# A change to a kernel

A Trainium2 kernel in Tile for eight cores. Each change is traced through the code before it is run; then its result is given, and at the end why.

## The inputs

From the reference program:

~~~python
kernel_name = 'mk_xattn_ffn_d2_seqx_r8_54e696'
~~~

The reference program's inputs, by name, type and shape, before any split over the cores:

~~~text
x: bfloat16 [32, 128, 128]
ctx_1024: bfloat16 [32, 128, 128]
L0_xattn_w_q: bfloat16 [128, 128]
L0_xattn_b_q: bfloat16 [128]
L0_xattn_w_k: bfloat16 [128, 128]
L0_xattn_b_k: bfloat16 [128]
L0_xattn_w_v: bfloat16 [128, 128]
L0_xattn_b_v: bfloat16 [128]
L0_xattn_w_o: bfloat16 [128, 128]
L0_xattn_b_o: bfloat16 [128]
L0_ffn_gate_w: bfloat16 [8, 128]
L0_ffn_expert_w: bfloat16 [8, 128, 128]
L1_xattn_Wq: bfloat16 [128, 128]
L1_xattn_bq: bfloat16 [128]
L1_xattn_Wk: bfloat16 [128, 128]
L1_xattn_bk: bfloat16 [128]
L1_xattn_Wv: bfloat16 [128, 128]
L1_xattn_bv: bfloat16 [128]
L1_xattn_Wo: bfloat16 [128, 128]
L1_xattn_bo: bfloat16 [128]
L1_ffn_router_w: bfloat16 [128, 8]
L1_ffn_gate_proj: bfloat16 [8, 128, 352]
L1_ffn_up_proj: bfloat16 [8, 128, 352]
L1_ffn_down_proj: bfloat16 [8, 352, 128]
~~~

## The kernel

This version passes the check below.

~~~python
import heapq
import numpy as np
import concourse.bass as bass
import concourse.tile as tile
from concourse import mybir
BF = mybir.dt.bfloat16
FH = mybir.dt.float16
F32 = mybir.dt.float32
U32 = mybir.dt.uint32
ACTF = mybir.ActivationFunctionType
ALU = mybir.AluOpType
PSUM = bass.MemoryType.PSUM
NB = 4
P = 128
H = 16
DH = 8
E = 8
F = 352
SCALE = float(1.0 / np.sqrt(8.0))
def input_shard_spec():
    ax = ("core_a", "core_b", "hbm")
    return {"x": (ax, None, None), "ctx_1024": (ax, None, None)}
def kernel(tc, ins, outs):
    nc = tc.nc
    out = outs[0]
    x_d, ctx_d = ins["x"], ins["ctx_1024"]
    hm = ((np.arange(P)[:, None] // DH) % 4 == np.arange(4)[None, :]).astype(np.float32)
    cst_d = nc.inline_tensor(np.concatenate([hm, np.tile(np.arange(8, dtype=np.float32), (P, 1))], axis=1), "c_f32")
    with (
        tc.tile_pool(name="const", bufs=1) as cp,
        tc.tile_pool(name="work", bufs=4) as wp,
        tc.tile_pool(name="ps", bufs=8, space=PSUM) as ps,
    ):
        def gen(shape, dt=F32):
            return ps.tile(shape, dt, name="g", tag="g")
        def wk(shape, dt, name, bufs=None):
            if bufs is None:
                return wp.tile(shape, dt, name=name, tag=name)
            return wp.tile(shape, dt, name=name, tag=name, bufs=bufs)
        cx = cp.tile([P, NB, P], BF, name="cx")
        nc.scalar.dma_start(out=cx[:], in_=ctx_d.rearrange("b t d -> t b d"))
        xb = cp.tile([P, NB, P], BF, name="xb")
        nc.sync.dma_start(out=xb[:], in_=x_d.rearrange("b t d -> t b d"))
        w0 = cp.tile([P, 4, P], BF, name="w0")
        names0 = ["L0_xattn_w_q", "L0_xattn_w_k", "L0_xattn_w_v", "L0_xattn_w_o"]
        nc.scalar.dma_start(out=w0[:, 1, :], in_=ins[names0[1]][:, :])
        cst = cp.tile([P, 12], F32, name="cst")
        nc.sync.dma_start(out=cst[:], in_=cst_d[:])
        hmask = cst[:, 0:4]
        iota8 = cst[:, 4:12]
        nc.sync.dma_start(out=w0[:, 0, :], in_=ins[names0[0]][:, :])
        nc.sync.dma_start(out=w0[:, 2, :], in_=ins[names0[2]][:, :])
        nc.sync.dma_start(out=w0[:, 3, :], in_=ins[names0[3]][:, :])
        bo = cp.tile([P, 2, P], BF, name="bo")
        nc.sync.dma_start(out=bo[:, 0, :], in_=ins["L0_xattn_b_o"][:].partition_broadcast(P))
        gw = cp.tile([E, P], BF, name="gw")
        nc.sync.dma_start(out=gw[:], in_=ins["L0_ffn_gate_w"][:, :])
        ew = cp.tile([P, E, P], BF, name="ew")
        nc.sync.dma_start(out=ew[:], in_=ins["L0_ffn_expert_w"].rearrange("e f h -> f e h"))
        w1 = cp.tile([P, 4, P], BF, name="w1")
        for i, n in enumerate(["L1_xattn_Wq", "L1_xattn_Wk", "L1_xattn_Wv", "L1_xattn_Wo"]):
            nc.sync.dma_start(out=w1[:, i, :], in_=ins[n][:, :])
        nc.sync.dma_start(out=bo[:, 1, :], in_=ins["L1_xattn_bo"][:].partition_broadcast(P))
        rw = cp.tile([P, E], BF, name="rw")
        nc.sync.dma_start(out=rw[:], in_=ins["L1_ffn_router_w"][:, :])
        wg = cp.tile([P, E * F + 32], BF, name="wg")
        wu = cp.tile([P, E * F + 32], BF, name="wu")
        nc.sync.dma_start(out=wg[:, :E * F].rearrange("d (e f) -> d e f", e=E),
                          in_=ins["L1_ffn_gate_proj"].rearrange("e d f -> d e f"))
        nc.sync.dma_start(out=wu[:, :E * F].rearrange("d (e f) -> d e f", e=E),
                          in_=ins["L1_ffn_up_proj"].rearrange("e d f -> d e f"))
        wd = cp.tile([P, E, 3, P], BF, name="wd")
        dn = ins["L1_ffn_down_proj"]
        nc.sync.dma_start(out=wd[:, :, 0, :], in_=dn[:, 0:128, :].rearrange("e f d -> f e d"))
        nc.sync.dma_start(out=wd[:, :, 1, :], in_=dn[:, 128:256, :].rearrange("e f d -> f e d"))
        nc.sync.dma_start(out=wd[:96, :, 2, :], in_=dn[:, 256:352, :].rearrange("e f d -> f e d"))
        with tc.manual_schedule(engines={mybir.EngineType.PE, mybir.EngineType.Activation, mybir.EngineType.DVE, mybir.EngineType.Pool}):
            zero = cp.tile([P, 512], BF, name="zero")
            idb = cp.tile([P, P], BF, name="idb")
            idh = cp.tile([P, P], FH, name="idh")
            mhalf = cp.tile([P, NB], F32, name="mhalf")
            pb = cp.tile([P, 4], BF, name="pb")
            pbf = cp.tile([P, 4], F32, name="pbf")
            nc.vector.memset(zero[:], 0.0)
            nc.vector.memset(idb[:], 1.0)
            nc.vector.memset(mhalf[:], -0.5)
            nc.gpsimd.affine_select(out=idb[:], in_=idb[:], pattern=[[-1, P]], compare_op=ALU.is_equal, fill=0.0,
                                    base=0, channel_multiplier=1)
            for i, n in enumerate(["L0_xattn_b_q", "L0_xattn_b_v", "L1_xattn_bq", "L1_xattn_bv"]):
                nc.gpsimd.dma_start(out=pb[:, i:i + 1], in_=ins[n][:].unsqueeze(1))
            nc.vector.tensor_copy(idh[:], idb[:])
            warm = gen([P, 512])
            for _ in range(7):
                nc.tensor.matmul(warm[:], lhsT=zero[:, 0:P], rhs=zero[:], start=True, stop=True)
            cxT = cp.tile([P, NB, P], BF, name="cxT")
            w0T = cp.tile([P, 4, P], BF, name="w0T")
            W = [[w0T[:, i, :] for i in range(4)], [w1[:, i, :] for i in range(4)]]
            xn0 = cp.tile([P, NB, P], FH, name="xn0")
            xnT = cp.tile([P, NB, P], FH, name="xnT")
            mv0 = cp.tile([P, NB, 2], F32, name="mv0")
            rs0 = cp.tile([P, NB], F32, name="rs0")
            KT, V = [None] * 2, [None] * 2
            KT[0] = cp.tile([P, 4, NB * P], FH, name="ktm0")
            KT[1] = cp.tile([P, 4, NB * P], FH, name="ktm1")
            V[0] = cp.tile([P, NB, H, DH + 1], FH, name="v0")
            V[1] = cp.tile([P, NB, H, DH + 1], FH, name="v1")
            def stats0(b):
                st = wk([P, 6], F32, "st")
                nc.vector.bn_stats(out=st[:], in_=xb[:, b, :])
                nc.vector.bn_aggr(out=mv0[:, b, :], in_=st[:])
            def rstd0(b0, b1):
                nc.vector.tensor_scalar(rs0[:, b0:b1], mv0[:, b0:b1, 1], 1e-5, None, ALU.add)
                nc.gpsimd.tensor_tensor(rs0[:, b0:b1], rs0[:, b0:b1], mhalf[:, b0:b1], ALU.pow)
            def norm0(b):
                nc.vector.tensor_scalar(xn0[:, b, :], xb[:, b, :], mv0[:, b, 0:1], rs0[:, b:b + 1], ALU.subtract, ALU.mult)
            def transposed(src_aps, ident, dt):
                tp = gen([P, len(src_aps), P], dt)
                for i, s in enumerate(src_aps):
                    nc.tensor.transpose(tp[:, i, :], s, ident)
                return tp
            stats0(0)
            rstd0(0, 1)
            t_cx = transposed([cx[:, b, :] for b in range(NB)], idb[:], BF)
            nc.scalar.copy(cxT[:], t_cx[:])
            t_wk = transposed([w0[:, 1, :]], idb[:], BF)
            nc.vector.tensor_copy(w0T[:, 1:2, :], t_wk[:])
            t_wq = transposed([w0[:, 0, :]], idb[:], BF)
            nc.vector.tensor_copy(w0T[:, 0:1, :], t_wq[:])
            g_k = gen([P, NB * P])
            nc.tensor.matmul(g_k[:], lhsT=W[0][1], rhs=cxT[:].rearrange("p b t -> p (b t)"), start=True, stop=True)
            norm0(0)
            t_x0 = transposed([xn0[:, 0, :]], idh[:], FH)
            for j in range(2):
                nc.scalar.mul(KT[0][:, j, :], g_k[:], hmask[:, j:j + 1])
            for j in range(2, 4):
                nc.vector.tensor_scalar(KT[0][:, j, :], g_k[:], hmask[:, j:j + 1], None, ALU.mult)
                if j == 2:
                    nc.vector.tensor_copy(xnT[:, 0:1, :], t_x0[:])
            nc.gpsimd.tensor_copy(pbf[:, 0:2], pb[:, 0:2])
            for b in range(1, NB):
                stats0(b)
            rstd0(1, 4)
            t_wv = transposed([w0[:, 2, :]], idb[:], BF)
            nc.scalar.copy(w0T[:, 2:3, :], t_wv[:])
            t_wo = transposed([w0[:, 3, :]], idb[:], BF)
            def setup1():
                yield "P", 0.1
                nc.gpsimd.memset(V[0][:, :, :, DH:DH + 1], 1.0)
                g = gen([P, NB, H, DH])
                for b in range(NB):
                    nc.tensor.matmul(g[:, b, :, :].rearrange("p h d -> p (h d)"), lhsT=cxT[:, b, :], rhs=W[0][2],
                                     start=True, stop=True)
                for b in range(1, NB):
                    norm0(b)
                yield "V", 0.7
                t_x = transposed([xn0[:, b, :] for b in range(1, NB)], idh[:], FH)
                yield "P", 0.3
                nc.vector.tensor_copy(xnT[:, 1:NB, :], t_x[:])
                yield "V", 0.3
                nc.vector.tensor_copy(V[0][:, :, :, 0:DH], g[:])
                yield "V", 0.6
                nc.scalar.copy(w0T[:, 3:4, :], t_wo[:])
                yield "A", 0.2
            ewT = cp.tile([P, E, P], BF, name="ewT")
            gwT = cp.tile([P, E], BF, name="gwT")
            cmask = cp.tile([P, P], BF, name="cmask")
            def setup2():
                yield None, 2.0
                tp = gen([P, E], BF)
                nc.tensor.transpose(tp[:], gw[:], idb[:E, :E])
                nc.vector.tensor_copy(gwT[:], tp[:])
                nc.gpsimd.memset(cmask[:], 0.0)
                nc.gpsimd.affine_select(out=cmask[:], in_=cmask[:], pattern=[[1, P]], compare_op=ALU.is_ge, fill=-30000.0,
                                        base=0, channel_multiplier=-1)
                nc.gpsimd.tensor_copy(pbf[:, 2:4], pb[:, 2:4])
                nc.gpsimd.memset(wg[:, E * F:], 0.0)
                nc.gpsimd.memset(wu[:, E * F:], 0.0)
                yield "G", 1.0
                for k in range(2):
                    tp = gen([P, 4, P], BF)
                    for i in range(4):
                        nc.tensor.transpose(tp[:, i, :], ew[:, 4 * k + i, :], idb[:])
                    yield "P", 0.45
                    nc.vector.tensor_copy(ewT[:, 4 * k:4 * k + 4, :], tp[:])
                    yield "V", 0.33
                kt = cp.tile([P, NB * P], FH, name="kt1")
                g = gen([P, NB * P])
                nc.tensor.matmul(g[:], lhsT=W[1][1], rhs=cxT[:].rearrange("p b t -> p (b t)"), start=True, stop=True)
                yield "P", 0.43
                nc.scalar.copy(kt[:], g[:])
                yield "A", 0.48
                for j in range(4):
                    nc.vector.tensor_scalar(KT[1][:, j, :], kt[:], hmask[:, j:j + 1], None, ALU.mult)
                    yield "V", 0.26
                nc.gpsimd.memset(V[1][:, :, :, DH:DH + 1], 1.0)
                g = gen([P, NB, H, DH])
                for b in range(NB):
                    nc.tensor.matmul(g[:, b, :, :].rearrange("p h d -> p (h d)"), lhsT=cxT[:, b, :], rhs=W[1][2],
                                     start=True, stop=True)
                yield "P", 0.43
                nc.scalar.copy(V[1][:, :, :, 0:DH], g[:])
                yield "A", 0.48
            def layernorm(src, dst):
                st = wk([P, 6], F32, "st")
                nc.vector.bn_stats(out=st[:], in_=src)
                mv = wk([P, 2], F32, "mv")
                yield "V", 0.2
                nc.vector.bn_aggr(out=mv[:], in_=st[:])
                yield "V", 0.08
                rs = wk([P, 1], F32, "rs")
                nc.gpsimd.tensor_scalar(rs[:], mv[:, 1:2], 1e-5, None, ALU.add)
                nc.gpsimd.tensor_tensor(rs[:], rs[:], mhalf[:, 0:1], ALU.pow)
                yield "G", 0.78
                nc.vector.tensor_scalar(dst, src, mv[:, 0:1], rs[:], ALU.subtract, ALU.mult)
                yield "V", 0.3
            def attention(l, b, xT):
                q = gen([P, P])
                nc.tensor.matmul(q[:], lhsT=W[l][0], rhs=xT, start=True, stop=True)
                yield "P", 0.11
                qT = wk([P, P], FH, "qT")
                nc.vector.tensor_scalar(qT[:], q[:], pbf[:, 2 * l:2 * l + 1], None, ALU.add)
                yield "V", 0.26
                pr = wk([P, H, P], BF, "pr")
                for hf in range(2):
                    ss = []
                    for k in range(2):
                        s = gen([P, 4, P])
                        if l == 1:
                            nc.tensor.matmul(s[:], lhsT=idb[:], rhs=cmask[:].unsqueeze(1).broadcast_to([P, 4, P]),
                                             start=True, stop=False, skip_group_check=True)
                        ss.append(s)
                    for j in range(4):
                        for k in range(2):
                            r = slice(64 * hf + 32 * k, 64 * hf + 32 * k + 32)
                            nc.tensor.matmul(ss[k][:, j, :], lhsT=KT[l][r, j, b * P:(b + 1) * P], rhs=qT[r, :],
                                             start=(l == 0), stop=True, skip_group_check=True)
                    yield "P", 0.6 + 0.6 * l
                    for k in range(2):
                        g4 = 2 * hf + k
                        nc.scalar.activation(pr[:, 4 * g4:4 * g4 + 4, :], ss[k][:], ACTF.Exp, scale=SCALE)
                        yield "A", 0.48
                o = gen([P, H, DH + 1])
                for h in range(H):
                    nc.tensor.matmul(o[:, h, :], lhsT=pr[:, h, :], rhs=V[l][:, b, h, :], start=True, stop=True)
                yield "P", 0.43
                rc = wk([P, H], F32, "rc")
                nc.vector.reciprocal(rc[:], o[:, :, DH])
                on = wk([P, H, DH], FH, "on")
                nc.vector.tensor_tensor(on[:], o[:, :, 0:DH], rc[:].unsqueeze(2).broadcast_to([P, H, DH]), ALU.mult)
                yield "V", 0.5
                tp = gen([P, P], FH)
                nc.tensor.transpose(tp[:], on[:].rearrange("p h d -> p (h d)"), idh[:])
                yield "P", 0.11
                oT = wk([P, P], FH, "oT")
                nc.vector.tensor_scalar(oT[:], tp[:], pbf[:, 2 * l + 1:2 * l + 2], None, ALU.add)
                yield "V", 0.2
                y = gen([P, P])
                nc.tensor.matmul(y[:], lhsT=idb[:], rhs=bo[:, l, :], start=True, stop=False)
                if l == 0:
                    nc.tensor.matmul(y[:], lhsT=idb[:], rhs=xb[:, b, :], start=False, stop=False)
                nc.tensor.matmul(y[:], lhsT=oT[:], rhs=W[l][3], start=False, stop=True)
                yield "P", 0.33
                return y
            def transpose1(src, dst):
                tp = gen([P, P], FH)
                nc.tensor.transpose(tp[:], src, idh[:])
                yield "P", 0.11
                nc.scalar.copy(dst, tp[:])
                yield "A", 0.16
            def spread(w8, xn, dst):
                dg = wk([P, E, P], FH, "dg")
                for k in range(2):
                    nc.gpsimd.affine_select(out=dg[:, 4 * k:4 * k + 4, :], in_=w8[:, 4 * k:4 * k + 4].unsqueeze(2).broadcast_to([P, 4, P]),
                                            pattern=[[0, 4], [-1, P]], compare_op=ALU.is_equal, fill=0.0, base=0, channel_multiplier=1)
                yield "G", 1.16
                for k in range(2):
                    g = gen([P, 4, P])
                    nc.tensor.matmul(g[:].rearrange("p e t -> p (e t)"), lhsT=xn,
                                     rhs=dg[:, 4 * k:4 * k + 4, :].rearrange("p e t -> p (e t)"), start=True, stop=True)
                    yield "P", 0.43
                    if k == 0:
                        nc.scalar.copy(dst[:, 4 * k:4 * k + 4, :], g[:])
                        yield "A", 0.48
                    else:
                        nc.vector.tensor_copy(dst[:, 4 * k:4 * k + 4, :], g[:])
                        yield "V", 0.6
            x3 = cp.tile([P, NB, P], F32, name="x3")
            x3nT = cp.tile([P, NB, P], FH, name="x3nT")
            xw = [cp.tile([P, E, 2, P], FH, name="xw%d" % i) for i in range(2)]
            fin = cp.tile([P, NB, P], BF, name="fin")
            state = {"exp": 0, "router": 0}
            def batch(b):
                y = yield from attention(0, b, xnT[:, b, :])
                x1 = wk([P, P], F32, "x1")
                nc.scalar.copy(x1[:], y[:])
                xn = wk([P, P], FH, "xn")
                yield from layernorm(y[:], xn[:])
                xT = wk([P, P], FH, "xT")
                yield from transpose1(xn[:], xT[:])
                gs = gen([P, E])
                nc.tensor.matmul(gs[:], lhsT=xT[:], rhs=gwT[:], start=True, stop=True)
                yield "P", 0.05
                m8 = wk([P, 8], F32, "m8")
                nc.vector.max(out=m8[:], in_=gs[:])
                yield "V", 0.1
                i8 = wk([P, 8], U32, "i8")
                nc.vector.max_index(out=i8[:], in_max=m8[:], in_values=gs[:])
                yield "V", 0.1
                oh = wk([P, E], FH, "oh")
                nc.vector.tensor_tensor(oh[:], iota8, i8[:, 0:1].broadcast_to([P, E]), ALU.is_equal)
                yield "V", 0.1
                xe = wk([P, E, P], FH, "xe")
                yield from spread(oh[:], xn[:], xe)
                y = gen([P, P])
                nc.tensor.matmul(y[:], lhsT=xT[:], rhs=idh[:], start=True, stop=False)
                for e in range(E):
                    nc.tensor.matmul(y[:], lhsT=xe[:, e, :], rhs=ewT[:, e, :], start=False, stop=(e == E - 1))
                yield "P", 0.9
                x2 = wk([P, P], F32, "x2")
                nc.vector.tensor_tensor(x2[:], y[:], x1[:], ALU.add)
                yield "V", 0.2
                xn = wk([P, P], FH, "xn")
                yield from layernorm(x2[:], xn[:])
                xT = wk([P, P], FH, "xT")
                yield from transpose1(xn[:], xT[:])
                y = yield from attention(1, b, xT[:])
                nc.vector.tensor_tensor(x3[:, b, :], y[:], x2[:], ALU.add)
                yield "V", 0.2
                state["exp"] += 1
                xn = wk([P, P], FH, "xn")
                yield from layernorm(x3[:, b, :], xn[:])
                yield from transpose1(xn[:], x3nT[:, b, :])
                rs = gen([P, E])
                nc.tensor.matmul(rs[:], lhsT=x3nT[:, b, :], rhs=rw[:], start=True, stop=True)
                yield "P", 0.05
                m8 = wk([P, 8], F32, "m8")
                nc.vector.max(out=m8[:], in_=rs[:])
                yield "V", 0.1
                df = wk([P, 2], F32, "df")
                nc.vector.tensor_tensor(df[:, 0:1], m8[:, 0:1], m8[:, 1:2], ALU.subtract)
                nc.scalar.activation(df[:, 1:2], df[:, 0:1], ACTF.Tanh, scale=0.5)
                i8 = wk([P, 8], U32, "i8")
                nc.vector.max_index(out=i8[:], in_max=m8[:], in_values=rs[:])
                yield "V", 0.15
                oh2 = wk([P, 2, E], F32, "oh2")
                nc.vector.tensor_tensor(oh2[:], iota8.unsqueeze(1).broadcast_to([P, 2, E]),
                                        i8[:, 0:2].unsqueeze(2).broadcast_to([P, 2, E]), ALU.is_equal)
                hd = wk([P, 2, E], F32, "hd")
                yield "V", 0.1
                nc.vector.tensor_tensor(hd[:, 0, :], oh2[:, 0, :], oh2[:, 1, :], ALU.subtract)
                nc.vector.tensor_tensor(hd[:, 1, :], oh2[:, 0, :], oh2[:, 1, :], ALU.add)
                yield "V", 0.2
                w8f = wk([P, E], F32, "w8f")
                nc.vector.scalar_tensor_tensor(w8f[:], hd[:, 0, :], df[:, 1:2], hd[:, 1, :], ALU.mult, ALU.add)
                yield "V", 0.1
                w8 = wk([P, E], FH, "w8")
                nc.vector.tensor_scalar(w8[:], w8f[:], 0.5, None, ALU.mult)
                yield "V", 0.1
                yield from spread(w8[:], xn[:], xw[b // 2][:, :, b % 2, :])
                state["router"] += 1
            def moe(hf):
                while state["exp"] < NB or state["router"] < 2 * hf + 2:
                    yield None, 0.3
                xT = x3nT[:, 2 * hf:2 * hf + 2, :].rearrange("p b t -> p (b t)")
                pend = None
                y = None
                def down(u, hh):
                    for k in range(2):
                        e, i = divmod(2 * u + k, 3)
                        kk = 96 if i == 2 else 128
                        for t in range(2):
                            nc.tensor.matmul(y[:, t, :], lhsT=hh[:kk, k, 128 * t:128 * t + 128], rhs=wd[:kk, e, i, :],
                                             start=(u == 0 and k == 0 and t == 0), stop=(u == 11 and k == 1), skip_group_check=True)
                for u in range(12):
                    gp = gen([P, 2, 256])
                    for k in range(2):
                        e, i = divmod(2 * u + k, 3)
                        c = e * F + 128 * i
                        nc.tensor.matmul(gp[:, k, :], lhsT=wg[:, c:c + 128], rhs=xT, start=True, stop=True)
                    sg = wk([P, 2, 256], FH, "sg", 3)
                    nc.scalar.activation(sg[:], gp[:], ACTF.Silu)
                    up = gen([P, 2, 256])
                    for k in range(2):
                        e, i = divmod(2 * u + k, 3)
                        c = e * F + 128 * i
                        nc.tensor.matmul(up[:, k, :], lhsT=wu[:, c:c + 128],
                                         rhs=xw[hf][:, e, :, :].rearrange("p b t -> p (b t)"), start=True, stop=True)
                    yield "P", 0.55
                    hh = wk([P, 2, 256], FH, "hh", 4)
                    nc.vector.tensor_tensor(hh[:], up[:], sg[:], ALU.mult)
                    if pend is not None:
                        if y is None:
                            y = gen([P, 2, P])
                        down(*pend)
                        yield "P", 0.3
                    pend = (u, hh)
                down(*pend)
                nc.vector.tensor_tensor(fin[:, 2 * hf:2 * hf + 2, :], y[:], x3[:, 2 * hf:2 * hf + 2, :], ALU.add)
            free = {"P": 0.0, "A": 0.0, "V": 0.0, "G": 0.0, None: 0.0}
            heap = [(0.0, 8, setup1()), (0.0, 9, setup2())] + [(2.4 * b, b, batch(b)) for b in range(NB)] + [(1.0, 10, moe(0)), (1.0, 11, moe(1))]
            heapq.heapify(heap)
            while heap:
                t, k, gen_ = heapq.heappop(heap)
                try:
                    e, dt = next(gen_)
                except StopIteration:
                    continue
                if e == "P":
                    dt *= 0.6
                done = (t if e is None else max(t, free[e])) + dt
                free[e] = done
                heapq.heappush(heap, (done + 0.17, k, gen_))
        every = cp.tile([P, 8, NB * P], BF, name="every")
        with tc.collective(replica_groups=[list(range(8))], shared_outs=[every[:]], sems=1) as cc:
            (recv,) = cc.sems
            cc.remote_dma_broadcast_einops(every[:], fin[:].rearrange("p b d -> p (b d)"), remote_sem=recv, repeat="R p f -> S p R f")
            cc.wait_inc(recv, 16, acquire=[every[:]])
        nc.sync.dma_start(out=out.rearrange("(r b) t d -> t r b d", r=8),
                          in_=every[:].rearrange("p r (b d) -> p r b d", b=NB))
~~~

## The check

Each version is built for the chip and then run in the instruction-level simulator with its race detector on. The run must end, and the outputs must be finite and agree with the reference within bounds. A version can fail by a data race, a semaphore race, a deadlock, NaN or inf, wrong values, a read of memory that it has not written, or a refusal by the build. The simulator fills memory that was never written with NaN and refuses most reads of bytes that still belong to an earlier tile. Tile gives a tile its slot at its first write; tiles of one tag take their slots in the order in which the code first writes them, while other ready work may be reordered; a deadlock over slots is found when the kernel is built.

## Change 1, to the kernel above

~~~diff
--- before.py
+++ after.py
@@ -216,13 +216,17 @@
             def attention(l, b, xT):
                 q = gen([P, P])
                 nc.tensor.matmul(q[:], lhsT=W[l][0], rhs=xT, start=True, stop=True)
-                yield "P", 0.11
+                yield "P", 0.06
                 qT = wk([P, P], FH, "qT")
-                nc.vector.tensor_scalar(qT[:], q[:], pbf[:, 2 * l:2 * l + 1], None, ALU.add)
-                yield "V", 0.26
+                if l == 0:
+                    nc.vector.tensor_scalar(qT[:], q[:], pbf[:, 2 * l:2 * l + 1], None, ALU.add)
+                    yield "V", 0.26
+                else:
+                    nc.scalar.activation(qT[:], q[:], ACTF.Identity, bias=pbf[:, 2 * l:2 * l + 1])
+                    yield "A", 0.25
                 pr = wk([P, H, P], BF, "pr")
+                ss = []
                 for hf in range(2):
-                    ss = []
                     for k in range(2):
                         s = gen([P, 4, P])
                         if l == 1:
@@ -232,17 +236,18 @@
                     for j in range(4):
                         for k in range(2):
                             r = slice(64 * hf + 32 * k, 64 * hf + 32 * k + 32)
-                            nc.tensor.matmul(ss[k][:, j, :], lhsT=KT[l][r, j, b * P:(b + 1) * P], rhs=qT[r, :],
+                            nc.tensor.matmul(ss[2 * hf + k][:, j, :], lhsT=KT[l][r, j, b * P:(b + 1) * P], rhs=qT[r, :],
                                              start=(l == 0), stop=True, skip_group_check=True)
-                    yield "P", 0.6 + 0.6 * l
-                    for k in range(2):
-                        g4 = 2 * hf + k
-                        nc.scalar.activation(pr[:, 4 * g4:4 * g4 + 4, :], ss[k][:], ACTF.Exp, scale=SCALE)
-                        yield "A", 0.48
-                o = gen([P, H, DH + 1])
-                for h in range(H):
-                    nc.tensor.matmul(o[:, h, :], lhsT=pr[:, h, :], rhs=V[l][:, b, h, :], start=True, stop=True)
-                yield "P", 0.43
+                    yield ("P", 0.4 + 0.5 * l) if hf == 0 else ("P", 0.4 + 0.5 * l, "bg")
+                o = None
+                for g4 in range(4):
+                    nc.scalar.activation(pr[:, 4 * g4:4 * g4 + 4, :], ss[g4][:], ACTF.Exp, scale=SCALE)
+                    yield ("A", 0.48, "run") if g4 < 3 else ("A", 0.48)
+                    if o is None:
+                        o = gen([P, H, DH + 1])
+                    for h in range(4 * g4, 4 * g4 + 4):
+                        nc.tensor.matmul(o[:, h, :], lhsT=pr[:, h, :], rhs=V[l][:, b, h, :], start=True, stop=True)
+                    yield ("P", 0.12) if g4 == 3 else ("P", 0.12, "bg")
                 rc = wk([P, H], F32, "rc")
                 nc.vector.reciprocal(rc[:], o[:, :, DH])
                 on = wk([P, H, DH], FH, "on")
@@ -250,40 +255,34 @@
                 yield "V", 0.5
                 tp = gen([P, P], FH)
                 nc.tensor.transpose(tp[:], on[:].rearrange("p h d -> p (h d)"), idh[:])
-                yield "P", 0.11
-                oT = wk([P, P], FH, "oT")
-                nc.vector.tensor_scalar(oT[:], tp[:], pbf[:, 2 * l + 1:2 * l + 2], None, ALU.add)
-                yield "V", 0.2
                 y = gen([P, P])
                 nc.tensor.matmul(y[:], lhsT=idb[:], rhs=bo[:, l, :], start=True, stop=False)
                 if l == 0:
                     nc.tensor.matmul(y[:], lhsT=idb[:], rhs=xb[:, b, :], start=False, stop=False)
+                yield "P", 0.18
+                oT = wk([P, P], FH, "oT")
+                if l == 0:
+                    nc.vector.tensor_scalar(oT[:], tp[:], pbf[:, 2 * l + 1:2 * l + 2], None, ALU.add)
+                    yield "V", 0.2
+                else:
+                    nc.scalar.activation(oT[:], tp[:], ACTF.Identity, bias=pbf[:, 2 * l + 1:2 * l + 2])
+                    yield "A", 0.25
                 nc.tensor.matmul(y[:], lhsT=oT[:], rhs=W[l][3], start=False, stop=True)
-                yield "P", 0.33
+                yield "P", 0.06
                 return y
             def transpose1(src, dst):
                 tp = gen([P, P], FH)
                 nc.tensor.transpose(tp[:], src, idh[:])
-                yield "P", 0.11
+                yield "P", 0.06
                 nc.scalar.copy(dst, tp[:])
                 yield "A", 0.16
-            def spread(w8, xn, dst):
+            def diagonals(w8):
                 dg = wk([P, E, P], FH, "dg")
                 for k in range(2):
                     nc.gpsimd.affine_select(out=dg[:, 4 * k:4 * k + 4, :], in_=w8[:, 4 * k:4 * k + 4].unsqueeze(2).broadcast_to([P, 4, P]),
                                             pattern=[[0, 4], [-1, P]], compare_op=ALU.is_equal, fill=0.0, base=0, channel_multiplier=1)
-                yield "G", 1.16
-                for k in range(2):
-                    g = gen([P, 4, P])
-                    nc.tensor.matmul(g[:].rearrange("p e t -> p (e t)"), lhsT=xn,
-                                     rhs=dg[:, 4 * k:4 * k + 4, :].rearrange("p e t -> p (e t)"), start=True, stop=True)
-                    yield "P", 0.43
-                    if k == 0:
-                        nc.scalar.copy(dst[:, 4 * k:4 * k + 4, :], g[:])
-                        yield "A", 0.48
-                    else:
-                        nc.vector.tensor_copy(dst[:, 4 * k:4 * k + 4, :], g[:])
-                        yield "V", 0.6
+                    yield ("G", 0.58, "run") if k == 0 else ("G", 0.58)
+                return dg
             x3 = cp.tile([P, NB, P], F32, name="x3")
             x3nT = cp.tile([P, NB, P], FH, name="x3nT")
             xw = [cp.tile([P, E, 2, P], FH, name="xw%d" % i) for i in range(2)]
@@ -293,6 +292,7 @@
                 y = yield from attention(0, b, xnT[:, b, :])
                 x1 = wk([P, P], F32, "x1")
                 nc.scalar.copy(x1[:], y[:])
+                yield "A", 0.16, "bg"
                 xn = wk([P, P], FH, "xn")
                 yield from layernorm(y[:], xn[:])
                 xT = wk([P, P], FH, "xT")
@@ -302,20 +302,31 @@
                 yield "P", 0.05
                 m8 = wk([P, 8], F32, "m8")
                 nc.vector.max(out=m8[:], in_=gs[:])
-                yield "V", 0.1
+                yield "V", 0.08
                 i8 = wk([P, 8], U32, "i8")
                 nc.vector.max_index(out=i8[:], in_max=m8[:], in_values=gs[:])
-                yield "V", 0.1
+                ys = wk([P, E, P], FH, "xe")
+                yv = []
+                for k in range(2):
+                    g = gen([P, 4, P])
+                    nc.tensor.matmul(g[:].rearrange("p e t -> p (e t)"), lhsT=xT[:],
+                                     rhs=ewT[:, 4 * k:4 * k + 4, :].rearrange("p e t -> p (e t)"), start=True, stop=True)
+                    yv.append(g)
+                yield "P", 0.43, "bg"
+                yield "V", 0.08
                 oh = wk([P, E], FH, "oh")
                 nc.vector.tensor_tensor(oh[:], iota8, i8[:, 0:1].broadcast_to([P, E]), ALU.is_equal)
-                yield "V", 0.1
-                xe = wk([P, E, P], FH, "xe")
-                yield from spread(oh[:], xn[:], xe)
+                yield "V", 0.08
+                nc.scalar.copy(ys[:, 0:4, :], yv[0][:])
+                yield "A", 0.48, "bg"
+                nc.vector.tensor_copy(ys[:, 4:8, :], yv[1][:])
+                yield "V", 0.6, "bg"
+                dg = yield from diagonals(oh[:])
                 y = gen([P, P])
-                nc.tensor.matmul(y[:], lhsT=xT[:], rhs=idh[:], start=True, stop=False)
+                nc.tensor.matmul(y[:], lhsT=idh[:], rhs=xn[:], start=True, stop=False)
                 for e in range(E):
-                    nc.tensor.matmul(y[:], lhsT=xe[:, e, :], rhs=ewT[:, e, :], start=False, stop=(e == E - 1))
-                yield "P", 0.9
+                    nc.tensor.matmul(y[:], lhsT=dg[:, e, :], rhs=ys[:, e, :], start=False, stop=(e == E - 1))
+                yield "P", 0.5
                 x2 = wk([P, P], F32, "x2")
                 nc.vector.tensor_tensor(x2[:], y[:], x1[:], ALU.add)
                 yield "V", 0.2
@@ -335,28 +346,40 @@
                 yield "P", 0.05
                 m8 = wk([P, 8], F32, "m8")
                 nc.vector.max(out=m8[:], in_=rs[:])
-                yield "V", 0.1
+                yield "V", 0.08
+                i8 = wk([P, 8], U32, "i8")
+                nc.vector.max_index(out=i8[:], in_max=m8[:], in_values=rs[:])
                 df = wk([P, 2], F32, "df")
                 nc.vector.tensor_tensor(df[:, 0:1], m8[:, 0:1], m8[:, 1:2], ALU.subtract)
+                yield "V", 0.2
                 nc.scalar.activation(df[:, 1:2], df[:, 0:1], ACTF.Tanh, scale=0.5)
-                i8 = wk([P, 8], U32, "i8")
-                nc.vector.max_index(out=i8[:], in_max=m8[:], in_values=rs[:])
-                yield "V", 0.15
+                yield "A", 0.1, "bg"
                 oh2 = wk([P, 2, E], F32, "oh2")
                 nc.vector.tensor_tensor(oh2[:], iota8.unsqueeze(1).broadcast_to([P, 2, E]),
                                         i8[:, 0:2].unsqueeze(2).broadcast_to([P, 2, E]), ALU.is_equal)
                 hd = wk([P, 2, E], F32, "hd")
+                nc.gpsimd.tensor_tensor(hd[:, 0, :], oh2[:, 0, :], oh2[:, 1, :], ALU.subtract)
+                nc.gpsimd.tensor_tensor(hd[:, 1, :], oh2[:, 0, :], oh2[:, 1, :], ALU.add)
                 yield "V", 0.1
-                nc.vector.tensor_tensor(hd[:, 0, :], oh2[:, 0, :], oh2[:, 1, :], ALU.subtract)
-                nc.vector.tensor_tensor(hd[:, 1, :], oh2[:, 0, :], oh2[:, 1, :], ALU.add)
-                yield "V", 0.2
+                yield "G", 0.35
                 w8f = wk([P, E], F32, "w8f")
                 nc.vector.scalar_tensor_tensor(w8f[:], hd[:, 0, :], df[:, 1:2], hd[:, 1, :], ALU.mult, ALU.add)
-                yield "V", 0.1
                 w8 = wk([P, E], FH, "w8")
                 nc.vector.tensor_scalar(w8[:], w8f[:], 0.5, None, ALU.mult)
-                yield "V", 0.1
-                yield from spread(w8[:], xn[:], xw[b // 2][:, :, b % 2, :])
+                yield "V", 0.3
+                dg = yield from diagonals(w8[:])
+                for k in range(2):
+                    g = gen([P, 4, P])
+                    nc.tensor.matmul(g[:].rearrange("p e t -> p (e t)"), lhsT=xn[:],
+                                     rhs=dg[:, 4 * k:4 * k + 4, :].rearrange("p e t -> p (e t)"), start=True, stop=True)
+                    yield "P", 0.22
+                    dst = xw[b // 2][:, 4 * k:4 * k + 4, b % 2, :]
+                    if k == 0:
+                        nc.scalar.copy(dst, g[:])
+                        yield "A", 0.48, "bg"
+                    else:
+                        nc.vector.tensor_copy(dst, g[:])
+                        yield "V", 0.6
                 state["router"] += 1
             def moe(hf):
                 while state["exp"] < NB or state["router"] < 2 * hf + 2:
@@ -402,14 +425,12 @@
             while heap:
                 t, k, gen_ = heapq.heappop(heap)
                 try:
-                    e, dt = next(gen_)
+                    e, dt, *kind = next(gen_)
                 except StopIteration:
                     continue
-                if e == "P":
-                    dt *= 0.6
                 done = (t if e is None else max(t, free[e])) + dt
                 free[e] = done
-                heapq.heappush(heap, (done + 0.17, k, gen_))
+                heapq.heappush(heap, (t if kind == ["bg"] else done if kind == ["run"] else done + 0.17, k, gen_))
         every = cp.tile([P, 8, NB * P], BF, name="every")
         with tc.collective(replica_groups=[list(range(8))], shared_outs=[every[:]], sems=1) as cc:
             (recv,) = cc.sems
~~~

### Trace

1. Hunks in order.
- `attention`: q cost 0.11 to 0.06. For l==1, qT and oT move to `nc.scalar.activation(... Identity, bias=...)`. `ss` keeps four score tiles of tag "g". The second score yield is "bg". `o` is filled four heads at a time, after each Exp. The `y` bias matmuls move before oT.
- `spread` becomes `diagonals` (tile "dg", Pool only).
- `batch`: a yield after x1. Expert products `ys` (tag "xe") are computed before selection through `yv` (two "g" tiles). The final sum uses `dg` as lhsT.
- Router: hd moves to Pool, max_index moves earlier, and spreading is inlined into `xw`.
- Driver: the factor 0.6 on "P" goes. "bg" pushes at t, "run" at done, and other yields at done + 0.17.

2. The driver decides the order in which instructions are written, and under `manual_schedule` that order stands for PE, Activation, DVE and Pool. The cost numbers are therefore correctness-relevant: a read by one generator must be written after its producer in another. The shared tiles are `xnT`, `V[0]`, `ewT`, `gwT`, `pbf`, `KT[1]`, `V[1]`, `cmask` and `w0T[:,3]`.

3. First trips of the heap, with (time, key):
- (0, 0) batch 0: q, P 0.06. free P = 0.06, pushed at 0.23.
- (0, 8) setup1: stops at its first `yield "P", 0.1`. free P = 0.16, pushed at 0.33.
- (0, 9) setup2: None 2.0, pushed at 2.17.
- (0.23, 0): qT, V 0.26. free V = 0.49, pushed at 0.66.
- (0.33, 8): `memset(V[0][:, :, :, DH:DH + 1], 1.0)`, value matmuls into `g`, three norm0. V 0.7 runs from 0.49 to 1.19, pushed at 1.36.
- (0.66, 0): scores hf=0, P 0.4 to 1.06, pushed at 1.23.
- (1.23, 0): scores hf=1, "bg". free P = 1.63, pushed at 1.23.
- (1.23, 0) again: Exp g4=0, `("A", 0.48, "run")`, done 1.71, pushed at 1.71.
- (1.36, 8): `t_x` transposes, P 0.3 from 1.63 to 1.93, pushed at 2.10.
- (1.71, 0): `o = gen(...)` and the matmuls of heads 0 to 3.

The moe generators only poll in between.

4. Who has written what those matmuls read? They read `rhs=V[l][:, b, h, :]`, which is nine columns of `V[0][:, 0, h, :]`. Column DH was set by the memset at 0.33. Columns 0 to 7 come only from `nc.vector.tensor_copy(V[0][:, :, :, 0:DH], g[:])`. In setup1 that line stands two yields after `t_x`. At 2.10 setup1 writes the xnT copy and yields V 0.3, from 2.10 to 2.40, pushed at 2.57. Only at 2.57 does the V copy get written, so the read at 1.71 precedes it.

5. The following trips. After heads 0 to 3 the "bg" pushes batch 0 at 1.71. Exp g4=1 runs 1.71 to 2.19. At 2.19 heads 4 to 7 are written, still ahead of 2.57. Exp g4=2 then runs to 2.67, and heads 8 to 11 follow the copy. Eight of batch 0's sixteen heads thus read columns that nothing has written. Can Tile's dependency tracking rescue this? It orders accesses as they are traced: the later copy waits for the earlier matmuls (WAR), never the reverse. `V[0]` comes from pool `cp`, where it is the only tile of its name, so its data bytes still hold the simulator's NaN fill.

6. Cross-check with the passing code, to test the arithmetic. There hf=0 cost 0.36, its two Exps came before hf=1, and `o` came after all four. The first Exp was written at 1.196 and the second at 1.846, while setup1 resumed at 1.366, 1.716 and 2.186. The V copy was written at 2.186, before hf=1 and before `o`. The old order satisfied the dependency; the change moves `o` ahead of it.

7. Propagation. A matmul over t with NaN in rhs gives NaN in `o[:, h, 0:8]`, h = 0 to 7. Column 8 is finite, so `rc` is finite, and `on` is NaN for those heads. The transpose and the W_o product spread the NaN to every column of `y`, then through x1 to `fin` and the output.

8. Does a slot deadlock at build come earlier? At 1.71 the open "g" tiles are t_wo, g, t_x and ss1 to ss3, plus the new `o`: seven of eight. At 2.10 t_x is read, and at 2.57 g. Batch 1 enters at 2.4 with q, when t_wo, g, o and ss3 remain open. The Exps that free scores depend only on PE work written earlier. Moe allocates only after `state["exp"]` reaches 4, past every attention. The later trips were not all counted, but no cycle appears.

9. Other shared reads. Batch 1 reads `xnT[:, 1, :]` at 2.4; the copy is written at 2.10, so it closes. `pbf[:, 2:4]` and `gwT` are written by setup2 at 2.17, and batch 0 needs them several microseconds later. `ewT` follows within a few microseconds and is needed only after layernorm and gating.

10. New operands. ACT reading q and an FH transpose from PSUM with a [P,1] fp32 SBUF bias is legal: the Trainium skill's PSUM page lets ScalarE read any dtype at element alignment. Pool's `hd` work touches only SBUF. `dg` as lhsT is diagonal in the token, so summing `dg[:, e, :]` against `ys[:, e, :]` selects each token's expert. `idh` with `xn` adds xn unchanged. The `y` group has one bank to itself, and only its first matmul has start=True. In `o`, each head is started and stopped at once on disjoint columns with no accumulation, so clearing bits harms nothing.

11. Weighing. The early read of `V[0]` is certain, because the heap is deterministic. It is a read of never-written bytes (G by cause), but those bytes hold the NaN fill and the tile is already partly written with its ones column. The likeliest first sign is therefore NaN at or after the `o` matmuls. A slot deadlock at build ranks well below. The forecast is failure by NaN.

Verdict before the run: it produces NaN or inf (chance of passing: 4 in 100).

### Result

The version read memory that it had not written, or went out of bounds.

~~~text
concourse.bass_interp.WorkerFailure: Worker process crashed during simulation: 1 (exit code 1), 2 (exit code 1), 3 (exit code 1), 4 (exit code 1), 5 (exit code 1), 6 (exit code 1), 7 (exit code 1), 8 (exit code 1)
Worker 1 raised RuntimeError: Attempt to read data for sbuf tensor v0_169 (id: 32) accessed memory that's partially uninitialized
(The other workers' errors are in this exception's `raised`, and on stderr.)
~~~

## Trying a fix

Steps 4 and 5 found it: the message's `v0_169` is the tile named "v0", `V[0]`, and "partially uninitialized" fits its state at 1.71: ones in column `DH`, nothing in columns 0 to 7. The V copy has to be written before `o` starts, so it moves to setup1's trip at 0.33.

~~~diff
--- before.py
+++ after.py
@@ -151,4 +151,5 @@
                     nc.tensor.matmul(g[:, b, :, :].rearrange("p h d -> p (h d)"), lhsT=cxT[:, b, :], rhs=W[0][2],
                                      start=True, stop=True)
+                nc.vector.tensor_copy(V[0][:, :, :, 0:DH], g[:])
                 for b in range(1, NB):
                     norm0(b)
@@ -158,5 +159,4 @@
                 nc.vector.tensor_copy(xnT[:, 1:NB, :], t_x[:])
                 yield "V", 0.3
-                nc.vector.tensor_copy(V[0][:, :, :, 0:DH], g[:])
                 yield "V", 0.6
                 nc.scalar.copy(w0T[:, 3:4, :], t_wo[:])
~~~

The copy directly follows its value matmuls and precedes `o` by more than one unit of heap time. All yields stay, so `xnT` is still copied at 2.10 before batch 1 reads it at 2.40, and `w0T[:, 3:4, :]` is written at 3.34, before the output product near 5.0. Tile `g` closes earlier. The main risk is a slot cycle over eight "g" tiles in later overlapping attentions, counted only in part. Chance of passing: 80 in 100.

The patched version passed the check.

The pass bears out the forecast: with the copy traced first the refusal is gone, and no slot cycle over "g" tiles was found at build. The patch cures the fault; it was not run on a chip. It gives up one overlap: the norms of batches 1 to 3 stand behind a copy that waits for PE. The moved copy's `yield "V", 0.6` stays without work. `KT[1]` and `V[1]` are still ordered only by estimated costs.

## Why change 1 failed

The rule comes from the code and the language: Tile derives dependencies from the order in which accesses are traced, so a late copy can only wait for early reads. Before the change `o` stood after all four Exps, and the copy preceded even the second half's scores. A chip would be harmed: nothing makes PE wait for the copy, so eight heads would multiply stale SBUF bytes (not run).

The trace in hindsight. The cause was right, the first sign was not. Steps 3 to 5 decided it, and their times recount. The times in step 6 (1.196, 1.846, 2.186) and the seven open tiles in step 8 also recount.

Step 11 is false: "The likeliest first sign is therefore NaN at or after the `o` matmuls". The simulator refuses the read itself, even of a partly written tile, so step 7's spread of NaN is never reached.

Step 2's claim that the written order stands under `manual_schedule` rested on unseen builder behaviour; the results fit it. Step 9's `ewT` timing was a guess, and `KT[1]`, `V[1]`, `cmask` and `w0T[:,3]` from step 2 were never closed by the trace; the patched version's pass shows no early read of them. Step 2's list of shared tiles is also incomplete: the moe generators read `x3`, `x3nT` and `xw`, which the batches write, and the last 32 columns of `wg` and `wu`, which setup2 writes. The first run reached simulation, so no slot deadlock was found at build.

To carry over. When a change moves a consumer earlier among generators interleaved by estimated costs, replay the queue and check that each shared tile's producer is written before its first reader; a tile with only its ones column set counts as partly unwritten.
